# A change to a kernel

A Trainium2 kernel in raw Bass. Each change is traced through the code before it is run; then its result is given, and at the end why.

## The inputs

From the reference program:

~~~python
kernel_name = 'mk_lm_tower_d2_tok_ids256_r4_881ea7'
~~~

The reference program's inputs, by name, type and shape:

~~~text
x: int32 [16, 128]
L0_tok_emb: float32 [64, 128]
L0_tok_W_upd: float32 [128, 128]
L0_tok_b_upd: float32 [128]
L0_tok_W_f: float32 [128, 128]
L0_tok_b_f: float32 [128]
L0_tok_decay_param: float32 [1]
L0_tok_norm_g: float32 [128]
L0_tok_norm_b: float32 [128]
L0_tok_cms_ln_g: float32 [4, 128]
L0_tok_cms_ln_b: float32 [4, 128]
L0_tok_cms_W1: float32 [4, 128, 512]
L0_tok_cms_b1: float32 [4, 512]
L0_tok_cms_W2: float32 [4, 512, 128]
L0_tok_cms_b2: float32 [4, 128]
L0_tok_head_W: float32 [128, 64]
L0_tok_head_b: float32 [64]
L0_attn_slow_W: float32 [1296, 64]
L0_attn_out_W: float32 [64, 256]
L0_attn_ln_g: float32 [64]
L0_attn_ln_b: float32 [64]
L0_ffn_Wr: float32 [64, 8]
L0_ffn_br: float32 [8]
L0_ffn_W1: float32 [8, 64, 128]
L0_ffn_b1: float32 [8, 128]
L0_ffn_W2: float32 [8, 128, 64]
L0_ffn_b2: float32 [8, 64]
L0_ffn_gamma: float32 [64]
L0_ffn_beta: float32 [64]
L1_attn_Wqk: float32 [128, 64]
L1_attn_Wv: float32 [64, 64]
L1_attn_Wpos: float32 [8, 3]
L1_attn_bpos: float32 [8]
L1_attn_Wproj: float32 [64, 64]
L1_attn_bproj: float32 [64]
L1_attn_gating: float32 [8]
L1_ffn_gamma: float32 [64]
L1_ffn_beta: float32 [64]
L1_ffn_Wr: float32 [64, 8]
L1_ffn_br: float32 [8]
L1_ffn_W1: float32 [8, 64, 128]
L1_ffn_b1: float32 [8, 128]
L1_ffn_W2: float32 [8, 128, 64]
L1_ffn_b2: float32 [8, 64]
~~~

## The kernel

This version passes the check below. Parts that the changes do not touch are left out, as marked.

~~~python
from contextlib import ExitStack
import concourse.bass as bass
from concourse import mybir
ALU = mybir.AluOpType
ACT = mybir.ActivationFunctionType
F32 = mybir.dt.float32
I32 = mybir.dt.int32
AX_X = mybir.AxisListType.X
EPS = 1e-5
P = 128
T = 16
DT = 128
NL = 4
VOC = 64
D = 64
NH, DH = 8, 32
HB = NH * DH
E, FF = 8, 128
HD = D // NH
CH = 4
NC = T // CH
NP = 2
TP = T // NP
UP = 2 * NL
# ... lines 25 to 36 left out
class Chain:
    def __init__(self, eng, sem):
        self.eng, self.sem, self.n = eng, sem, 0
    def __call__(self, ins):
        ins.then_inc(self.sem, 1)
        self.n += 1
    def settle(self):
        self.eng.wait_ge(self.sem, self.n)
def pieces(n, step=4):
    return [(r, min(r + step, n)) for r in range(0, n, step)]
def gram_base(t):
# ... lines 48 to 55 stand in the diff
def build(nc, a):
    ROW, NROW = offsets(ROWS)
    COL, NCOL = offsets(COLS)
    with ExitStack() as ctx:
        def sb(name, shape, dt=F32):
            return ctx.enter_context(nc.sbuf_tensor(name, shape, dt))
        def sem(name):
            return ctx.enter_context(nc.semaphore(name))
        bank = [ctx.enter_context(nc.psum_tensor(f"bank{i}", [P, 512], F32)) for i in range(8)]
        rows = sb("rows", [P, NROW])
        cols = sb("cols", [P, NCOL])
        ident = sb("ident", [P, P])
# ... lines 68 to 80 left out
        sloww = sb("sloww", [P, 5 * HB + 2 * NH])
        outw = sb("outw", [P, 2, D])
        wr = [sb(f"wr_{k}", [P, E]) for k in range(2)]
        hsel = sb("hsel", [P, 4])
# ... lines 85 to 87 left out
        def col(name, k=0, parts=P):
            lo = COL[name][0]
            return cols[0:parts, lo + k:lo + k + 1]
        H = sb("H", [P, T, D])
        XN = sb("XN", [P, T, D])
        X = sb("X", [P, T, DT])
# ... lines 94 to 97 left out
        xa = sb("xa", [P, 2, 512])
        G = sb("G", [P, 8, 512])
        decay = sb("decay", [P, 4])
        KT = sb("KT", [P, 4, T, P])
# ... lines 102 to 128 stand in the diff
        keep = KKf[:, 2 * N:3 * N]
        memT = KKf[:, 3 * N:4 * N]
        QQf = QT[:].rearrange("p g t n -> p (g t n)")
        iszero = QQf[:, 0:N]
        RKf = RK[:].rearrange("p t h -> p (t h)")
# ... lines 134 to 136 left out
        UVf = UV[:].rearrange("p t n h -> p (t n h)")
        xn_tok = UVf[:, 4096:5120].rearrange("p (k t d) -> p k t d", k=2, t=CH)
        xb_tok = UVf[:, 5120:7168].rearrange("p (k t d) -> p k t d", k=NC, t=CH)
        xtmp = UVf[:, 0:2048].rearrange("p (t d) -> p t d", t=T)
        G2 = [G[:], KKf[:, 0:4096].rearrange("p (e n) -> p e n", e=E)]
# ... lines 142 to 163 left out
        YB = [X[:].rearrange("p t d -> p (t d)")[:, 1024 * k:1024 * k + 1024].rearrange("p (t d) -> p t d", t=T)
# ... lines 165 to 169 left out
        s = {n: sem(n) for n in """
            load_tok load_rows load_emb load_mlp load_attn load_experts stored
            consts dve_chain act_chain pool_chain
            ln_var ln_rstd decay_exp utab_mm tables_ready u_mm mem_ready x_mm norm_scaled norm_done
# ... lines 174 to 180 stand in the diff
            y_ready f1_norm f_affine
            p_rel p_sub p_exp p_done p_T p_evict gate_exp
            d_norm d_T d_xT d_q d_qd d_k d_kcopy d_v d_vcopy s_mm s_max nm_T aug_ready st_mm p_ready av_mm pos_mm
            comb_done at_T at_xT proj_mm d_add hb_ready
# ... lines 185 to 188 left out
        for p in range(NP):
# ... lines 190 to 208 left out
        def rstd_pool(pool, ch, key, n):
            i = LNI[key]
            k = i % 4
            pool.wait_ge(s["ln_var"], i + 1)
            ch(pool.tensor_scalar(rstd[:, k, 0:n], mv[:, k, 0:n, 1], EPS, None, ALU.add))
            ch.settle()
            pool.tensor_tensor(rstd[:, k, 0:n], rstd[:, k, 0:n], neghalf[:, 0:n], ALU.pow).then_inc(s["ln_rstd"], 1)
# ... lines 216 to 235 left out
        def _(sp):
# ... lines 237 to 243 left out
            sp.dma_start(sloww[0:D], a["sloww"]).then_inc(s["load_attn"], 16)
# ... lines 245 to 253 left out
            for c in range(NC):
                sp.wait_ge(s["out_done"], c + 1)
                sp.dma_start(a["out"][:, CH * c:CH * c + CH, :], H[:, CH * c:CH * c + CH, :]).then_inc(s["stored"], 16)
            sp.wait_ge(s["stored"], 16 * NC)
        @block.gpsimd
        def _(pool):
# ... lines 260 to 288 left out
            pool.affine_select(out=hsel[:], in_=hsel[:], compare_op=ALU.is_ge, fill=0.0, base=DH - 1,
                               pattern=[[DH, 4]], channel_multiplier=-1).then_inc(s["pad"], 1)
            pool.wait_ge(s["load_rows"], 32)
            b2 = row("b2").rearrange("p (l d) -> p l d", l=NL)
            def affine(c):
                rstd_pool(pool, ch, ("norm", c), CH)
                xc = X[:, CH * c:CH * c + CH, :]
                pool.wait_ge(s["norm_scaled"], c + 1)
# ... lines 297 to 300 left out
                pool.tensor_tensor(xc, xc, b, ALU.add).then_inc(s["norm_done"], 1)
            def prepare(w):
                i, c = unit(w)
                rstd_pool(pool, ch, ("tok", w), CH)
# ... lines 305 to 308 left out
                pool.tensor_tensor(xb_tok[:, c], X[:, CH * c:CH * c + CH, :],
                                   b2[:, i, :].unsqueeze(1).broadcast_to([P, CH, DT]), ALU.add).then_inc(s["xb_ready"], 1)
            def keys(t):
# ... lines 312 to 320 stand in the diff
                                   ALU.mult).then_inc(s["a_keys"], 1)
            def products(t):
# ... lines 323 to 332 stand in the diff
                    R = r1_ - r0
                    if i >= 2:
                        pool.wait_ge(s["query_mm"], i - 1)
                    pool.tensor_tensor(PC[:, i % 2, :, 0:R, :], KT[:, 0:2, r0:r1_, :],
                                       QT[:, :, t, :].unsqueeze(2).broadcast_to([P, 2, R, P]),
                                       ALU.mult).then_inc(s["query_p"], 1)
# ... lines 339 to 341 left out
            for v in range(UP):
                if v + 1 < UP:
                    prepare(v + 1)
                if v in (1, 3):
# ... lines 346 to 361 stand in the diff
                    ch(pool.memset(w2f[D:P, 1024:1280], 0.0))
# ... lines 363 to 374 stand in the diff
                rstd_pool(pool, ch, ("f0", c), CH)
            pool.wait_ge(s["x_norm"], 1)
            for k in range(2):
                pool.tensor_tensor(b2x[:, k], eb2[k][:].unsqueeze(1).broadcast_to([P, T, D]),
                                   m16[:].unsqueeze(2).broadcast_to([P, T, D]), ALU.mult).then_inc(s["b2x_ready"], 1)
# ... lines 380 to 390 left out
            pool.tensor_tensor(rel2, rel, rel, ALU.mult).then_inc(s["p_rel"], 1)
            pool.wait_ge(s["w_ready"], 1)
            for c in range(NC):
                for t in range(CH * c, CH * c + CH):
                    if t >= 2:
                        pool.wait_ge(s["x_down"], t - 1)
                    pool.tensor_tensor(w2w[:, t % 2], ew2[0][:], wts[:, t].unsqueeze(2).broadcast_to([P, E, D]),
                                       ALU.mult).then_inc(s["w2w_ready"], 1)
# ... lines 399 to 406 left out
                pool.tensor_tensor(H[:, r, :], H[:, r, :], yb, ALU.add).then_inc(s["f_affine"], 1)
            for c in range(NC):
                rstd_pool(pool, ch, ("d", c), CH)
                r = slice(CH * c, CH * c + CH)
                pool.wait_ge(s["f_affine"], NC)
                pool.wait_ge(s["d_norm"], c + 1)
                pool.tensor_tensor(H[:, r, :], H[:, r, :], row("bproj").unsqueeze(1).broadcast_to([P, CH, D]),
                                   ALU.add).then_inc(s["hb_ready"], 1)
# ... lines 415 to 418 left out
        def _(act):
            ch = Chain(act, s["act_chain"])
            act.wait_ge(s["load_rows"], 32)
            act.activation(decay[:, 0:1], row("decay"), ACT.Exp, scale=-1.0).then_inc(s["decay_exp"], 1)
            def evict_T(w):
# ... lines 424 to 429 left out
                act.activation(xT[:, w % 2, :], bank[0][:], ACT.Identity, bias=col("ln_b", i),
                               scale=col("ln_g", i)).then_inc(s["tok_hT"], 1)
            def gelus(w):
                i, c = unit(w)
                for f in range(4):
# ... lines 435 to 437 left out
                    act.activation(G[:, 4 * (w % 2) + f, :], bank[1 + f % 2][:], ACT.Gelu,
                                   bias=col("b1", 4 * i + f)).then_inc(s["tok_gelu"], 1)
            def head(p):
                for c in (2 * p, 2 * p + 1):
                    act.wait_ge(s["head_T"], c + 1)
                    if c % 2:
                        act.wait_ge(s["head_mm"], c)
                    act.activation(xT[:, 1, :], bank[0][:], ACT.Copy).then_inc(s["head_xT"], 1)
# ... lines 446 to 459 stand in the diff
                act.wait_ge(s["a_qkv"], t + 1)
# ... lines 461 to 467 stand in the diff
                act.wait_ge(s["a_sub"], t + 1)
                act.activation(ker[:, k, :], kdd[:, k, :], ACT.Exp)
# ... lines 470 to 490 stand in the diff
                    act.wait_ge(s["e_sub"], t + 1)
                act.activation(hs[:, t % 2, :], bank[7][:, 0:HB], ACT.Copy).then_inc(s["hs_saved"], 1)
                if t + 1 < T:
                    act.activation(er[:, (t + 1) % 2, :], dd[:, (t + 1) % 2, :], ACT.Exp).then_inc(s["h_exp"], 1)
            def state_T(t):
# ... lines 496 to 498 left out
                act.activation(hsT[:, t % 2, :], bank[0][:, 0:HB], ACT.Copy).then_inc(s["o_evict"], 1)
# ... lines 500 to 520 left out
            def experts(k, c):
# ... lines 522 to 526 left out
                if k == 0:
                    act.activation(dst, src, ACT.Copy).then_inc(s["x_xT"], 1)
                else:
                    act.activation(dst, src, ACT.Identity, bias=col("beta1", parts=D),
                                   scale=col("gamma1", parts=D)).then_inc(s["x_xT"], 1)
            def expert_gelus(k, c):
                x = NC * k + c
                for e in range(E):
# ... lines 535 to 537 left out
                    act.activation(G2[x % 2][:, e, :], bank[2 + e % 2][:], ACT.Gelu,
                                   bias=col(f"eb1{k}", e)).then_inc(s["x_gelu"], 1)
            act.wait_ge(s["mean_mm"], 1)
            act.activation(meanT[:], bank[7][0:D, 0:T], ACT.Copy, scale=1.0 / P).then_inc(s["mean_ready"], 1)
# ... lines 542 to 546 left out
            act.activation(gate[:, 0, :], row("gating"), ACT.Exp, scale=-1.0).then_inc(s["gate_exp"], 1)
            act.wait_ge(s["wT_mm"], 1)
            act.activation(wtsT[:], bank[7][:, 256:384], ACT.Copy).then_inc(s["wT_ready"], 1)
            for g in range(2):
                act.wait_ge(s["p_T"], g + 1)
                act.activation(posT[:, 4 * g:4 * g + 4, :].rearrange("p h n -> p (h n)"), bank[g][:],
                               ACT.Copy).then_inc(s["p_evict"], 1)
# ... lines 554 to 556 left out
            for c in range(NC):
# ... lines 558 to 562 left out
                for h in range(NH):
                    act.activation(qd[0:D, h, :], bank[1][0:D, :], ACT.Copy,
                                   scale=m16[0:D, h:h + 1]).then_inc(s["d_qd"], 1)
# ... lines 566 to 589 left out
            act.activation(wtsT[:], bank[7][:, 256:384], ACT.Copy).then_inc(s["wT_ready"], 1)
# ... lines 591 to 593 left out
        def _(pe):
            mm = nc.tensor.matmul
            pe.wait_ge(s["load_emb"], 64)
            mm(bank[0][0:VOC, 0:DT], embT[:], wupd[:], start=True, stop=True).then_inc(s["utab_mm"], 1)
            pe.wait_ge(s["tables_ready"], 1)
            def embed(c):
                if c >= 2:
                    pe.wait_ge(s["norm_scaled"], c - 1)
# ... lines 602 to 611 left out
                last.then_inc(s["x_mm"], 1)
# ... lines 613 to 619 left out
            def up(w):
                i, c = unit(w)
                pe.wait_ge(s["tok_hT"], w + 1)
                for f in range(4):
                    if 4 * w + f >= 2:
                        pe.wait_ge(s["tok_gelu"], 4 * w + f - 1)
                    mm(bank[1 + f % 2][:], w1[:, i, P * f:P * f + P], xT[:, w % 2, :],
                       start=True, stop=True).then_inc(s["tok_up"], 1)
            def down(w):
                i, c = unit(w)
                pe.wait_ge(s["tok_gelu"], 4 * w + 4)
# ... lines 631 to 637 left out
            def head(p):
                pe.wait_ge(s["tok_add"], UP * (p + 1))
                pe.wait_ge(s["tok_hT"], UP + 1 if p == 0 else 2 * UP)
                if p:
                    pe.wait_ge(s["o_evict"], TP - 1)
                    pe.wait_ge(s["o_add"], TP - 1)
                for c in (2 * p, 2 * p + 1):
                    if c % 2:
                        pe.wait_ge(s["head_xT"], c)
                    for j in range(CH):
                        last = nc.tensor.transpose(bank[0][:, P * j:P * j + P], X[:, CH * c + j, :], ident[:])
                    last.then_inc(s["head_T"], 1)
                    pe.wait_ge(s["head_xT"], c + 1)
                    if c % 2:
                        pe.wait_ge(s["head_add"], c)
                    for j in range(CH):
                        last = mm(bank[3][:, VOC * j:VOC * j + VOC], xT[:, 1, P * j:P * j + P], headw[:],
# ... lines 655 to 705 stand in the diff
                o = bank[4 + t % 2]
                if t >= 2:
                    pe.wait_ge(s["coef_read"], t - 1)
                for j, (r0, r1_) in enumerate(pieces(t)):
# ... lines 710 to 717 stand in the diff
                    i = query_base(t) + j
                    pe.wait_ge(s["query_p"], i + 1)
                    for r in range(r0, r1_):
                        for g in range(2):
                            last = mm(o[:, 256 + 8 * r + 4 * g:256 + 8 * r + 4 * g + 4], PC[:, i % 2, g, r - r0, :],
# ... lines 723 to 747 stand in the diff
                pe.wait_ge(s["tok_hT"], min(UP + t + 3, 2 * UP))
                if t:
                    pe.wait_ge(s["o_evict"], t)
                for n in range(2):
                    last = nc.tensor.transpose(bank[0][:, P * n:P * n + P], hs[:, t % 2, P * n:P * n + P], ident[:])
# ... lines 753 to 777 left out
            for p in range(NP):
                head(p)
                project(p)
# ... lines 781 to 793 stand in the diff
                        down(w)
                    if t:
# ... lines 796 to 806 stand in the diff
            def turn_x(k, c):
                x = NC * k + c
                if x >= 2:
                    pe.wait_ge(s["x_xT"], x - 1)
                src = XN if k == 0 else YB[0]
                for j in range(CH):
                    last = tr(bank[x % 2][0:D, P * j:P * j + P], src[:, CH * c + j, :], ident[:])
                last.then_inc(s["x_T"], 1)
            def expert_up(k, c):
                x = NC * k + c
# ... lines 817 to 840 left out
            def bias(k):
                tr(bank[7][:, 256:384], wts[:].rearrange("p t e -> p (t e)"), ident[:]).then_inc(s["wT_mm"], 1)
# ... lines 843 to 848 left out
            pe.wait_ge(s["x_norm"], NC)
# ... lines 850 to 853 left out
            mm(bank[7][0:T, 64:64 + E], meanT[:], wr[0][0:D], start=True, stop=True).then_inc(s["logit_mm"], 1)
            pe.wait_ge(s["r_prob"], 1)
            mm(bank[7][0:T, 96:96 + E], ones[0:T, 0:T], rout[0:T, 0, :], start=True, stop=True).then_inc(s["load_mm"], 1)
# ... lines 857 to 966 left out
        def _(dve):
# ... lines 968 to 990 left out
            dve.tensor_tensor(embf[:], emb[:], row("b_f", parts=VOC), ALU.add).then_inc(s["tables_ready"], 1)
            def embed(c):
                dve.wait_ge(s["u_mm"], c + 1)
                dve.tensor_tensor_scan(memT[:, 512 * c:512 * c + 512], keep[:, 512 * c:512 * c + 512],
                                       bank[4 + c % 2][:], 0.0, ALU.mult, ALU.add).then_inc(s["mem_ready"], 1)
                dve.wait_ge(s["x_mm"], c + 1)
                tiles = [bank[6 + c % 2][:, DT * j:DT * j + DT] for j in range(CH)]
                norm_stats(dve, ch, ("norm", c), tiles)
                norm_apply(dve, ("norm", c), tiles, [xtmp[:, CH * c + j, :] for j in range(CH)])\
                    .then_inc(s["norm_scaled"], 1)
# ... lines 1001 to 1010 left out
            def unit_norm(w):
                if w >= 2:
                    dve.wait_ge(s["tok_T"], w - 1)
                norm_apply(dve, ("tok", w), unit_tiles(w), [xn_tok[:, w % 2, j, :] for j in range(CH)])\
                    .then_inc(s["tok_norm"], 1)
            def add(w):
# ... lines 1017 to 1019 left out
                dve.tensor_tensor(X[:, CH * c:CH * c + CH, :], bank[3][:].rearrange("p (t d) -> p t d", t=CH),
                                  xb_tok[:, c], ALU.add).then_inc(s["tok_add"], 1)
            def head(p):
                for c in (2 * p, 2 * p + 1):
                    dve.wait_ge(s["head_mm"], c + 1)
                    dve.tensor_tensor(H[:, CH * c:CH * c + CH, :],
                                      bank[3][:, 0:CH * VOC].rearrange("p (t d) -> p t d", t=CH),
                                      row("head_b").unsqueeze(1).broadcast_to([P, CH, VOC]), ALU.add).then_inc(s["head_add"], 1)
            hd = "p (h j) -> p h j"
            def rk_max(t):
                k = t % 2
                b6 = bank[6 if t % 2 == 0 else 3]
                dve.wait_ge(s["a_qkv"], t + 1)
# ... lines 1033 to 1038 stand in the diff
                ch(dve.tensor_copy(beta[:, t].rearrange("p n h -> p (n h)"), b6[:, HB:HB + 16]))
                ch.settle()
                dve.tensor_tensor(kdd[:, k, :].rearrange(hd, h=NH), rk,
                                  mx[:, k, :].unsqueeze(2).broadcast_to([P, NH, DH]), ALU.subtract).then_inc(s["a_sub"], 1)
            def tile_sums(t):
                k = t % 2
                bt = beta[:, t].rearrange("p n h -> p (n h)")
                dve.wait_ge(s["a_acts"], t + 1)
                ch(dve.scalar_tensor_tensor(out=e1[:, k, :], in0=e1[:, k, :], scalar=1.0, in1=r1[:, k, :],
                                            op0=ALU.min, op1=ALU.add))
                dve.wait_ge(s["a_rexp"], t + 1)
                ch(dve.tensor_scalar(bt, bt, 1.0, None, ALU.add))
                ch(dve.tensor_reduce(smallv[:, 2 + k, 16:24], ker[:, k, :].rearrange(hd, h=NH), AX_X, ALU.add))
                ch.settle()
                ch(dve.tensor_reduce(smallv[:, 2 + k, 0:16], e1[:, k, :].rearrange(hd, h=2 * NH), AX_X, ALU.add))
                ch(dve.reciprocal(bt, bt))
                if t >= 2:
                    dve.wait_ge(s["a_keys"], t - 1)
                ch.settle()
                dve.reciprocal(smallv[:, k, 0:24], smallv[:, 2 + k, 0:24]).then_inc(s["a_elu"], 1)
            def project(p):
                for c in (2 * p, 2 * p + 1):
                    r = range(CH * c, CH * c + CH)
                    dve.wait_ge(s["head_add"], c + 1)
                    norm_stats(dve, ch, ("a1", c), [H[:, t, :] for t in r])
                    ch(norm_apply(dve, ("a1", c), [H[:, t, :] for t in r], [XN[:, t, :] for t in r]))
# ... lines 1065 to 1089 stand in the diff
                                  mx[:, t % 2, :].unsqueeze(2).broadcast_to([P, NH, DH]), ALU.subtract).then_inc(s["e_sub"], 1)
            def query_sum(t):
                if t:
                    dve.wait_ge(s["h_exp"], t)
                ch(dve.tensor_reduce(smallv[:, 4, 0:NH], er[:, t % 2, :].rearrange(hd, h=NH), AX_X, ALU.add))
                ch.settle()
                ch(dve.reciprocal(smallv[:, 5, 0:NH], smallv[:, 4, 0:NH]))
# ... lines 1097 to 1139 stand in the diff
                if t % CH == 0:
                    dve.wait_ge(s["a_hx"], t // CH + 1)
                dve.wait_ge(s["o_mm"], t + 1)
                dve.tensor_tensor(H[:, t, :], bank[3][:, 0:D], H[:, t, :], ALU.add).then_inc(s["o_add"], 1)
# ... lines 1144 to 1146 left out
            unit_norm(0)
            for v in range(UP):
                if v + 1 < UP:
                    unit_stats(v + 1)
                    unit_norm(v + 1)
                if v in (1, 3):
                    embed(2 + v // 2)
                add(v)
            unit_stats(UP)
            unit_norm(UP)
            for p in range(NP):
                head(p)
                project(p)
                dve.wait_ge(s["a_keys"], TP * (p + 1))
# ... lines 1161 to 1166 stand in the diff
                    query_sub(TP)
            out_add(T - 1)
            sub, mul, plus = ALU.subtract, ALU.mult, ALU.add
            tt = dve.tensor_tensor
# ... lines 1171 to 1174 left out
            for c in range(NC):
                r = range(CH * c, CH * c + CH)
                dve.wait_ge(s["o_add"], CH * c + CH)
                norm_stats(dve, ch, ("f0", c), [H[:, t, :] for t in r])
                norm_apply(dve, ("f0", c), [H[:, t, :] for t in r], [XN[:, t, :] for t in r]).then_inc(s["x_norm"], 1)
# ... lines 1180 to 1291 left out
            for c in range(NC):
# ... lines 1293 to 1327 left out
                hc = H[:, CH * c:CH * c + CH, :]
# ... lines 1329 to 1360 left out
            for c in range(NC):
# ... lines 1362 to 1368 left out
                hc = H[:, CH * c:CH * c + CH, :]
# ... lines 1370 to 1423 left out
~~~

## The check

Each version is built for the chip and then run in the instruction-level simulator with its race detector on. The run must end, and the outputs must be finite and agree with the reference within bounds. A version can fail by a data race, a semaphore race, a deadlock, NaN or inf, wrong values, a read of memory that it has not written, or a refusal by the build. The simulator fills memory that was never written with NaN and refuses most reads of bytes that still belong to an earlier tile.

## Change 1, to the kernel above

~~~diff
--- before.py
+++ after.py
@@ -48,8 +48,23 @@
     return sum(len(pieces(i)) for i in range(t))
 def query_base(t):
     return sum(len(pieces(i + 1)) for i in range(t))
-def upd_count(t):
-    return gram_base(t) + query_base(t)
+def combos():
+    out = []
+    for p in range(NP):
+        first, end = TP * p, TP * p + TP
+        if p:
+            out += [("held", first, r0, r1) for r0, r1 in pieces(first, 2)]
+        for t in range(first, end):
+            out += [("fast", t, r0, r1) for r0, r1 in pieces(t + 1)]
+            if t + 1 < end:
+                out += [("held", t + 1, r0, r1) for r0, r1 in pieces(t + 1, 2)]
+            out += [("rec", t, r0, r1) for r0, r1 in pieces(t + 1)]
+    return out
+COMBOS = combos()
+def combos_of(kind, t):
+    return [(i, r0, r1) for i, (k, s, r0, r1) in enumerate(COMBOS) if k == kind and s == t]
+def summed(kind, t):
+    return combos_of(kind, t)[-1][0] + 1
 def unit(w):
     p, v = divmod(w, UP)
     return v // 2, 2 * p + v % 2
@@ -102,27 +117,29 @@
         QT = sb("QT", [P, 2, T, P])
         RK = sb("RK", [P, T, HB])
         UV = sb("UV", [P, T, 2, HB])
-        PB = sb("PB", [P, 2, 4, 2 * HB])
+        PB = sb("PB", [P, 4, 4 * HB])
         PC = sb("PC", [P, 2, 2, 4, P])
         PD = sb("PD", [P, 4, HB])
-        CZ = sb("CZ", [P, T, 2, NH])
+        CG = sb("CG", [P, 2, T, 2, NH])
+        CQ = sb("CQ", [P, 2, T, NH])
+        CR = sb("CR", [P, T, NH])
         beta = sb("beta", [P, T, 2, NH])
         er = sb("er", [P, 2, HB])
         dd = sb("dd", [P, 2, HB])
         hs = sb("hs", [P, 2, HB])
         hsT = sb("hsT", [P, 2, HB])
-        e1 = PB[:, 0, 0:2, :]
-        r1 = PB[:, 0, 2:4, :]
+        PBf = PB[:].rearrange("p k n -> p (k n)")
+        e1, r1 = (PBf[:, 1024 * k:1024 * k + 1024].rearrange("p (k n) -> p k n", k=2) for k in range(2))
+        ker, kdd = (PBf[:, 2048 + 512 * k:2560 + 512 * k].rearrange("p (k n) -> p k n", k=2) for k in range(2))
         PCf = PC[:].rearrange("p k g r n -> p (k g r n)")
-        kq = PCf[:, 0:1024].rearrange("p (k n) -> p k n", k=2)
-        ker = PCf[:, 1024:1536].rearrange("p (k n) -> p k n", k=2)
-        kdd = PCf[:, 1536:2048].rearrange("p (k n) -> p k n", k=2)
+        kq = PCf.rearrange("p (k n) -> p k n", k=4)
         smallv = sb("smallv", [P, 8, 32])
         mx = sb("mx", [P, 2, 8])
-        def gram_buf(t, i):
+        PF = KT[:, 2].rearrange("p t n -> p (t n)").rearrange("p (k g r n) -> p k g r n", k=2, g=2, r=4)
+        def rec_products(t, j):
             if t < TP:
-                return KT[:, :, TP + 4 * (i % 2):TP + 4 * (i % 2) + 4, :]
-            return G[:, 4 * (i % 2):4 * (i % 2) + 4, :].rearrange("p g (r n) -> p g r n", r=4)
+                return KT[:, 3].rearrange("p t n -> p (t n)")[:, 1024 * j:1024 * j + 1024].rearrange("p (r n) -> p r n", r=4)
+            return G[:, 2 * j:2 * j + 2, :].rearrange("p g n -> p (g n)").rearrange("p (r n) -> p r n", r=4)
         KKf = KT[:].rearrange("p g t n -> p (g t n)")
         tok = KKf[:, 0:N].bitcast(I32)
         onehot = KKf[0:VOC, N:2 * N]
@@ -174,7 +191,7 @@
             xb_ready tok_norm tok_T tok_hT tok_up tok_gelu tok_down tok_add
             head_T head_xT head_mm head_add
             a_norm a_hx a_T a_oT a_qkv a_acts a_sub a_rexp a_elu a_keys fm_T fm_done pad
-            gram_p gram_mm query_p query_mm coef_mm coef_read upd_p upd_mm acc_done h_exp e_sub hs_saved
+            gram_p gram_mm rec_p rec_read query_p query_mm coef_read upd_p upd_mm acc_done h_exp e_sub hs_saved
             o_T o_evict o_mm o_add
             masks b2x_ready x_norm mean_mm mean_ready logit_mm r_sub r_exp r_prob load_mm r_spread
             spread_mm w_ready wT_mm wT_ready bias_mm base_ready w2w_ready x_T x_xT x_up x_gelu x_down y_read
@@ -312,9 +329,9 @@
                 k = t % 2
                 hd = "p (h j) -> p h j"
                 pool.wait_ge(s["a_elu"], t + 1)
-                if t >= 2:
-                    pool.wait_ge(s["fm_T"], 2 * (t - 1) - 1)
-                ch(pool.tensor_tensor(kq[:, k, :].rearrange(hd, j=DH), e1[:, k, :].rearrange(hd, j=DH),
+                if t >= 4:
+                    pool.wait_ge(s["fm_T"], t - 3)
+                ch(pool.tensor_tensor(kq[:, t % 4, :].rearrange(hd, j=DH), e1[:, k, :].rearrange(hd, j=DH),
                                       smallv[:, k, 0:16].unsqueeze(2).broadcast_to([P, 2 * NH, DH]), ALU.mult))
                 pool.tensor_tensor(RK[:, t, :].rearrange(hd, j=DH), ker[:, k, :].rearrange(hd, j=DH),
                                    smallv[:, k, 16:24].unsqueeze(2).broadcast_to([P, NH, DH]),
@@ -323,10 +340,14 @@
                 for j, (r0, r1_) in enumerate(pieces(t)):
                     i = gram_base(t) + j
                     R = r1_ - r0
+                    if t >= 2 and t != TP and j < len(pieces(t - 1)):
+                        pool.wait_ge(s["rec_read"], gram_base(t - 1) + j + 1)
+                    pool.tensor_tensor(rec_products(t, j)[:, 0:R, :], RK[:, r0:r1_, :],
+                                       RK[:, t, :].unsqueeze(1).broadcast_to([P, R, HB]), ALU.mult).then_inc(s["rec_p"], 1)
                     if i >= 2:
                         pool.wait_ge(s["gram_mm"], i - 1)
-                    pool.tensor_tensor(gram_buf(t, i)[:, :, 0:R, :], KT[:, :, r0:r1_, :],
-                                       KT[:, :, t, :].unsqueeze(2).broadcast_to([P, 4, R, P]),
+                    pool.tensor_tensor(PF[:, i % 2, :, 0:R, :], KT[:, 0:2, r0:r1_, :],
+                                       KT[:, 0:2, t, :].unsqueeze(2).broadcast_to([P, 2, R, P]),
                                        ALU.mult).then_inc(s["gram_p"], 1)
                 for j, (r0, r1_) in enumerate(pieces(t + 1)):
                     i = query_base(t) + j
@@ -346,16 +367,15 @@
                     affine(2 + v // 2)
             prepare(UP)
             for p in range(NP):
+                for c in (2 * p, 2 * p + 1):
+                    rstd_pool(pool, ch, ("a1", c), CH)
+                    rstd_pool(pool, ch, ("a2", c), CH)
+                    hc = H[:, CH * c:CH * c + CH, :]
+                    pool.wait_ge(s["a_norm"], c + 1)
+                    pool.tensor_tensor(hc, hc, XN[:, CH * c:CH * c + CH, :], ALU.add).then_inc(s["a_hx"], 1)
                 for t in range(TP * p, TP * p + TP):
-                    if t % CH == 0:
-                        c = t // CH
-                        rstd_pool(pool, ch, ("a1", c), CH)
-                        rstd_pool(pool, ch, ("a2", c), CH)
-                        hc = H[:, CH * c:CH * c + CH, :]
-                        pool.wait_ge(s["a_norm"], c + 1)
-                        pool.tensor_tensor(hc, hc, XN[:, CH * c:CH * c + CH, :], ALU.add).then_inc(s["a_hx"], 1)
                     keys(t)
-                pool.wait_ge(s["fm_done"], 2 * TP * (p + 1))
+                pool.wait_ge(s["fm_done"], TP * (p + 1))
                 if p:
                     pool.wait_ge(s["tok_down"], 2 * UP)
                     pool.wait_ge(s["a_keys"], 2 * TP)
@@ -363,12 +383,17 @@
                     ch.settle()
                     pool.memset(w1f[D:P, 0:2048], 0.0).then_inc(s["pad"], 1)
                     pool.wait_ge(s["pad"], 2)
-                products(TP * p)
+                    products(TP)
+                    products(TP + 1)
+                else:
+                    pool.wait_ge(s["a_keys"], TP)
+                    products(0)
+                    products(1)
                 for t in range(TP * p, TP * p + TP):
                     if p == 0 and t + 1 < UP:
                         prepare(UP + t + 1)
-                    if (t + 1) % TP:
-                        products(t + 1)
+                    if t + 2 < TP * p + TP:
+                        products(t + 2)
             pool.wait_ge(s["load_experts"], 16 * 12)
             pool.wait_ge(s["masks"], 2)
             for c in range(NC):
@@ -446,14 +471,9 @@
             def qkv_bank(t, j):
                 return bank[(4, 5, 6)[j] if t % 2 == 0 else (1, 2, 3)[j]]
             def turned(t):
-                act.wait_ge(s["fm_T"], 2 * t + 1)
-                if t == TP:
-                    act.wait_ge(s["gram_mm"], gram_base(TP))
+                act.wait_ge(s["fm_T"], t + 1)
                 ch(act.activation(QT[:, :, t, :], bank[0][:, 0:HB].rearrange("p (g n) -> p g n", g=2), ACT.Copy))
                 act.activation(KT[:, 0:2, t, :], bank[0][:, HB:].rearrange("p (g n) -> p g n", g=2),
-                               ACT.Copy).then_inc(s["fm_done"], 1)
-                act.wait_ge(s["fm_T"], 2 * t + 2)
-                act.activation(KT[:, 2:4, t, :], bank[0][:, 0:HB].rearrange("p (g n) -> p g n", g=2),
                                ACT.Copy).then_inc(s["fm_done"], 1)
             def tile_acts(t):
                 k = t % 2
@@ -461,7 +481,7 @@
                 if t >= 2:
                     act.wait_ge(s["a_keys"], t - 1)
                 if t == TP:
-                    act.wait_ge(s["upd_mm"], upd_count(TP))
+                    act.wait_ge(s["upd_mm"], summed("rec", TP - 1))
                 act.activation(e1[:, k, :], qkv_bank(t, 0)[:], ACT.Exp)
                 act.activation(r1[:, k, :], qkv_bank(t, 0)[:], ACT.Relu)
                 act.activation(UV[:, t].rearrange("p n h -> p (n h)"), qkv_bank(t, 1)[:], ACT.Copy).then_inc(s["a_acts"], 1)
@@ -470,21 +490,17 @@
                 bt = beta[:, t].rearrange("p n h -> p (n h)")
                 act.activation(bt, bt, ACT.Exp, scale=-1.0).then_inc(s["a_rexp"], 1)
             def project(p):
-                for t in range(TP * p, TP * p + TP):
-                    if t % CH == 0:
-                        c = t // CH
-                        act.wait_ge(s["a_T"], c + 1)
-                        if c >= 2:
-                            act.wait_ge(s["a_qkv"], CH * (c - 1))
-                        act.activation(xa[0:D, c % 2, :], bank[0][0:D, :], ACT.Identity, bias=col("aln_b", parts=D),
-                                       scale=col("aln_g", parts=D)).then_inc(s["a_oT"], 1)
-                    tile_acts(t)
-                    if t % CH:
-                        turned(t - 1)
-                    if t % CH == CH - 1:
-                        turned(t)
+                for c in (2 * p, 2 * p + 1):
+                    act.wait_ge(s["a_T"], c + 1)
+                    act.activation(xa[0:D, c % 2, :], bank[0][0:D, :], ACT.Identity, bias=col("aln_b", parts=D),
+                                   scale=col("aln_g", parts=D)).then_inc(s["a_oT"], 1)
+                for v in range(TP + 2):
+                    if v < TP:
+                        tile_acts(TP * p + v)
+                    if v >= 2:
+                        turned(TP * p + v - 2)
             def state(t):
-                act.wait_ge(s["upd_mm"], upd_count(t + 1))
+                act.wait_ge(s["upd_mm"], summed("rec", t))
                 if t >= 2:
                     act.wait_ge(s["o_T"], t - 1)
                 if t + 1 < T:
@@ -655,51 +671,47 @@
                                   start=True, stop=True)
                     last.then_inc(s["head_mm"], 1)
             def keys_T(t):
-                k = t % 2
                 pe.wait_ge(s["a_keys"], t + 1)
                 if t:
-                    pe.wait_ge(s["fm_done"], 2 * t)
+                    pe.wait_ge(s["fm_done"], t)
                 for g in range(4):
-                    last = nc.tensor.transpose(bank[0][:, P * g:P * g + P], kq[:, k, P * g:P * g + P], ident[:])
-                last.then_inc(s["fm_T"], 1)
-                pe.wait_ge(s["fm_done"], 2 * t + 1)
-                for g in range(2):
-                    last = nc.tensor.transpose(bank[0][:, P * g:P * g + P], RK[:, t, P * g:P * g + P], ident[:])
+                    last = nc.tensor.transpose(bank[0][:, P * g:P * g + P], kq[:, t % 4, P * g:P * g + P], ident[:])
                 last.then_inc(s["fm_T"], 1)
             def project(p):
                 if p == 0:
                     pe.wait_ge(s["load_attn"], 32)
                     pe.wait_ge(s["pad"], 1)
-                for t in range(TP * p, TP * p + TP):
-                    c = t // CH
-                    if t % CH == 0:
-                        pe.wait_ge(s["a_norm"], c + 1)
-                        if t:
-                            pe.wait_ge(s["fm_done"], 2 * t)
-                        if t % TP == 0:
-                            pe.wait_ge(s["head_xT"], 2 * p + 2)
-                            pe.wait_ge(s["head_add"], 2 * p + 2)
-                            pe.wait_ge(s["tok_gelu"], 4 * (UP + 1) if p == 0 else 8 * UP)
-                            pe.wait_ge(s["x_mm"], NC)
-                            pe.wait_ge(s["norm_scaled"], NC)
-                            if p:
-                                pe.wait_ge(s["acc_done"], TP)
-                                pe.wait_ge(s["coef_read"], TP)
-                        for j in range(CH):
-                            last = nc.tensor.transpose(bank[0][0:D, P * j:P * j + P], X[:, t + j, 0:D], ident[:])
-                        last.then_inc(s["a_T"], 1)
-                        pe.wait_ge(s["a_oT"], c + 1)
-                    if t % TP >= 2:
-                        pe.wait_ge(s["a_acts"], t - 1)
-                        pe.wait_ge(s["a_sub"], t - 1)
-                    o = xa[:, c % 2, P * (t % CH):P * (t % CH) + P]
-                    mm(qkv_bank(t, 0)[:], o, sloww[:, 0:512], start=True, stop=True)
-                    mm(qkv_bank(t, 1)[:], o, sloww[:, 512:1024], start=True, stop=True)
-                    mm(qkv_bank(t, 2)[:, 0:HB + 16], o, sloww[:, 1024:], start=True, stop=True).then_inc(s["a_qkv"], 1)
-                    if t % CH:
-                        keys_T(t - 1)
-                    if t % CH == CH - 1:
-                        keys_T(t)
+                pe.wait_ge(s["head_xT"], 2 * p + 2)
+                pe.wait_ge(s["head_add"], 2 * p + 2)
+                pe.wait_ge(s["tok_gelu"], 4 * (UP + 1) if p == 0 else 8 * UP)
+                pe.wait_ge(s["x_mm"], NC)
+                pe.wait_ge(s["norm_scaled"], NC)
+                if p:
+                    pe.wait_ge(s["acc_done"], TP)
+                    pe.wait_ge(s["coef_read"], TP)
+                for c in (2 * p, 2 * p + 1):
+                    pe.wait_ge(s["a_norm"], c + 1)
+                    if c:
+                        pe.wait_ge(s["a_oT"], c)
+                    for j in range(CH):
+                        last = nc.tensor.transpose(bank[0][0:D, P * j:P * j + P], X[:, CH * c + j, 0:D], ident[:])
+                    last.then_inc(s["a_T"], 1)
+                for v in range(TP + 2):
+                    t = TP * p + v
+                    if v < TP:
+                        if v % CH == 0:
+                            pe.wait_ge(s["a_oT"], t // CH + 1)
+                        if v >= 2:
+                            pe.wait_ge(s["a_acts"], t - 1)
+                            pe.wait_ge(s["a_sub"], t - 1)
+                        o = xa[:, t // CH % 2, P * (t % CH):P * (t % CH) + P]
+                        mm(qkv_bank(t, 0)[:], o, sloww[:, 0:512], start=True, stop=True)
+                        mm(qkv_bank(t, 1)[:], o, sloww[:, 512:1024], start=True, stop=True)
+                        mm(qkv_bank(t, 2)[:, 0:HB + 16], o, sloww[:, 1024:], start=True, stop=True).then_inc(s["a_qkv"], 1)
+                    if v == 2:
+                        pe.wait_ge(s["a_oT"], 2 * p + 2)
+                    if v >= 2:
+                        keys_T(t - 2)
             def qkv_bank(t, j):
                 return bank[(4, 5, 6)[j] if t % 2 == 0 else (1, 2, 3)[j]]
             def coefficients(t):
@@ -710,8 +722,8 @@
                     i = gram_base(t) + j
                     pe.wait_ge(s["gram_p"], i + 1)
                     for r in range(r0, r1_):
-                        for g in range(4):
-                            last = mm(o[:, 16 * r + 4 * g:16 * r + 4 * g + 4], gram_buf(t, i)[:, g, r - r0, :], hsel[:],
+                        for g in range(2):
+                            last = mm(o[:, 8 * r + 4 * g:8 * r + 4 * g + 4], PF[:, i % 2, g, r - r0, :], hsel[:],
                                       start=True, stop=True)
                     last.then_inc(s["gram_mm"], 1)
                 for j, (r0, r1_) in enumerate(pieces(t + 1)):
@@ -723,25 +735,23 @@
                                       hsel[:], start=True, stop=True)
                     last.then_inc(s["query_mm"], 1)
             def held(t):
-                for j, (r0, r1_) in enumerate(pieces(t)):
-                    i = upd_count(t) + j
+                for i, r0, r1_ in combos_of("held", t):
                     pe.wait_ge(s["upd_p"], i + 1)
-                    if j == 0 and t > 1:
+                    if r0 == 0 and t > 1:
                         pe.wait_ge(s["acc_done"], t)
                     for r in range(r0, r1_):
-                        last = mm(bank[6][:], ident[:], PB[:, i % 2, r - r0, :], start=(r == 0), stop=(r == t - 1))
+                        last = mm(bank[6][:], ident[:], PB[:, i % 4, 512 * (r - r0):512 * (r - r0) + 512],
+                                  start=(r == 0), stop=(r == t - 1))
                     last.then_inc(s["upd_mm"], 1)
-            def read_out(t):
-                for j, (r0, r1_) in enumerate(pieces(t + 1)):
-                    i = upd_count(t) + len(pieces(t)) + j
+            def read_out(kind, t):
+                for i, r0, r1_ in combos_of(kind, t):
                     pe.wait_ge(s["upd_p"], i + 1)
-                    if j == 0 and t > 0:
+                    if kind == "fast" and r0 == 0 and t > 0:
                         pe.wait_ge(s["hs_saved"], t)
                         pe.wait_ge(s["e_sub"], t)
                     for r in range(r0, r1_):
-                        for n in range(2):
-                            last = mm(bank[7][:, 0:HB], ident[:], PB[:, i % 2, r - r0, HB * n:HB * n + HB],
-                                      start=(r == 0 and n == 0), stop=(r == t and n == 1))
+                        last = mm(bank[7][:, 0:HB], ident[:], PB[:, i % 4, HB * (r - r0):HB * (r - r0) + HB],
+                                  start=(kind == "fast" and r == 0), stop=(kind == "rec" and r == t))
                     last.then_inc(s["upd_mm"], 1)
             def state_T(t):
                 pe.wait_ge(s["hs_saved"], t + 1)
@@ -781,13 +791,18 @@
                 pe.wait_ge(s["a_acts"], TP * (p + 1))
                 pe.wait_ge(s["a_sub"], TP * (p + 1))
                 coefficients(TP * p)
+                coefficients(TP * p + 1)
+                if p:
+                    held(TP)
                 for t in range(TP * p, TP * p + TP):
                     w = UP + t
-                    held(t)
+                    read_out("fast", t)
                     if p == 0 and w + 1 < 2 * UP:
                         if t >= 2:
                             pe.wait_ge(s["o_evict"], t - 1)
                         turn(w + 1)
+                    if (t + 1) % TP:
+                        held(t + 1)
                     if p == 0:
                         if t >= 2:
                             pe.wait_ge(s["o_add"], t - 1)
@@ -796,11 +811,11 @@
                         state_T(t - 1)
                     if p == 0 and w + 1 < 2 * UP:
                         up(w + 1)
-                    if (t + 1) % TP:
-                        coefficients(t + 1)
+                    if t + 2 < TP * p + TP:
+                        coefficients(t + 2)
                     if t:
                         out_projection(t - 1)
-                    read_out(t)
+                    read_out("rec", t)
             state_T(T - 1)
             out_projection(T - 1)
             tr = nc.tensor.transpose
@@ -1033,6 +1048,7 @@
                 if t >= 2:
                     dve.wait_ge(s["a_rexp"], t - 1)
                 if t == TP:
+                    dve.wait_ge(s["upd_mm"], summed("rec", TP - 1))
                     dve.wait_ge(s["query_mm"], query_base(TP))
                 rk = b6[:, 0:HB].rearrange(hd, h=NH)
                 ch(dve.tensor_reduce(mx[:, k, :], rk, AX_X, ALU.max))
@@ -1065,25 +1081,54 @@
                     ch.settle()
                     norm_stats(dve, ch, ("a2", c), [XN[:, t, :] for t in r])
                     norm_apply(dve, ("a2", c), [XN[:, t, :] for t in r], [X[:, t, 0:D] for t in r]).then_inc(s["a_norm"], 1)
-                    for t in r:
-                        rk_max(t)
-                        if t % CH:
-                            tile_sums(t - 1)
-                    tile_sums(r[-1])
-            n_p = 0
-            def combine(coef, r0, r1_):
-                nonlocal n_p
-                if n_p >= 2:
-                    dve.wait_ge(s["upd_mm"], n_p - 1)
-                R = r1_ - r0
-                ins = dve.tensor_tensor(PB[:, n_p % 2, 0:R, :].rearrange("p r (g j) -> p (r g) j", g=2 * NH),
-                                        UV[:, r0:r1_].rearrange("p r n (h j) -> p (r n h) j", h=NH),
-                                        coef[:, 16 * r0:16 * r1_].unsqueeze(2).broadcast_to([P, R * 2 * NH, DH]), ALU.mult)
-                ins.then_inc(s["upd_p"], 1)
-                n_p += 1
+                for t in range(TP * p, TP * p + TP):
+                    rk_max(t)
+                    if t % TP:
+                        tile_sums(t - 1)
+                tile_sums(TP * p + TP - 1)
+            def combine(kind, t):
+                for i, r0, r1_ in combos_of(kind, t):
+                    if i >= 4:
+                        dve.wait_ge(s["upd_mm"], i - 3)
+                    R = r1_ - r0
+                    if kind == "held":
+                        out = PB[:, i % 4, 0:R * 2 * HB].rearrange("p (g j) -> p g j", j=DH)
+                        u = UV[:, r0:r1_].rearrange("p r n (h j) -> p (r n h) j", h=NH)
+                        co = CG[:, t % 2, r0:r1_].rearrange("p r n h -> p (r n h)").unsqueeze(2).broadcast_to([P, R * 2 * NH, DH])
+                    else:
+                        out = PB[:, i % 4, 0:R * HB].rearrange("p (r h j) -> p r h j", r=R, h=NH)
+                        u = UV[:, r0:r1_, 0 if kind == "fast" else 1].rearrange("p r (h j) -> p r h j", h=NH)
+                        co = CQ[:, t % 2, r0:r1_] if kind == "fast" else CR[:, r0:r1_]
+                        co = co.unsqueeze(3).broadcast_to([P, R, NH, DH])
+                    dve.tensor_tensor(out, u, co, ALU.mult).then_inc(s["upd_p"], 1)
+            def take_coefficients(t):
+                for j, (r0, r1_) in enumerate(pieces(t)):
+                    dve.wait_ge(s["rec_p"], gram_base(t) + j + 1)
+                    dve.tensor_reduce(CG[:, t % 2, r0:r1_, 1, :],
+                                      rec_products(t, j)[:, 0:r1_ - r0, :].rearrange("p r (g j) -> p r g j", g=NH),
+                                      AX_X, ALU.add).then_inc(s["rec_read"], 1)
+                dve.wait_ge(s["query_mm"], query_base(t + 1))
+                if t:
+                    ch(dve.tensor_copy(CG[:, t % 2, 0:t, 0, :], bank[4 + t % 2][:, 0:8 * t].rearrange("p (r h) -> p r h", h=NH)))
+                dve.tensor_copy(CQ[:, t % 2, 0:t + 1, :],
+                                bank[4 + t % 2][:, 256:256 + 8 * (t + 1)].rearrange("p (r h) -> p r h", h=NH))\
+                    .then_inc(s["coef_read"], 1)
+                dve.wait_ge(s["coef_read"], t + 1)
+                dve.wait_ge(s["rec_read"], gram_base(t + 1))
+                ch.settle()
+            def updates(t):
+                uv = UV[:, t].rearrange("p n h -> p (n h)")
+                if t:
+                    dve.wait_ge(s["upd_mm"], summed("held", t))
+                    ch(dve.tensor_tensor(uv, uv, bank[6][:], ALU.subtract))
+                    ch.settle()
+                ut = uv.rearrange("p (g j) -> p g j", j=DH)
+                dve.tensor_tensor(ut, ut, beta[:, t].rearrange("p n h -> p (n h)").unsqueeze(2)
+                                  .broadcast_to([P, 2 * NH, DH]), ALU.mult).then_inc(s["acc_done"], 1)
+                dve.wait_ge(s["acc_done"], t + 1)
             def query_sub(t):
                 h = bank[7][:, 0:HB].rearrange(hd, h=NH)
-                dve.wait_ge(s["upd_mm"], upd_count(t))
+                dve.wait_ge(s["upd_mm"], summed("rec", t - 1))
                 ch(dve.tensor_reduce(mx[:, t % 2, :], h, AX_X, ALU.max))
                 ch.settle()
                 dve.tensor_tensor(dd[:, t % 2, :].rearrange(hd, h=NH), h,
@@ -1097,43 +1142,33 @@
             def step(t, p):
                 w = UP + t
                 k = t % 2
+                if t % TP:
+                    query_sub(t)
+                combine("fast", t)
                 if p == 0 and t + 1 < UP:
                     unit_stats(w + 1)
-                if t % TP:
-                    query_sub(t)
-                dve.wait_ge(s["query_mm"], query_base(t + 1))
-                for r0, r1_ in pieces(t):
-                    combine(bank[4 + k], r0, r1_)
-                if p == 0 and t + 1 < UP:
-                    unit_norm(w + 1)
-                dve.tensor_copy(CZ[:, 0:t + 1, 0, :], bank[4 + k][:, 256:256 + 8 * (t + 1)].rearrange("p (r h) -> p r h", h=NH))\
-                    .then_inc(s["coef_read"], 1)
+                if (t + 1) % TP:
+                    take_coefficients(t + 1)
+                    if p == 0 and t + 1 < UP:
+                        unit_norm(w + 1)
+                    combine("held", t + 1)
                 query_sum(t)
                 for r0, r1_ in pieces(t + 1):
                     R = r1_ - r0
                     ch(dve.tensor_tensor(PD[:, 0:R, :], RK[:, r0:r1_, :],
                                          er[:, k, :].unsqueeze(1).broadcast_to([P, R, HB]), ALU.mult))
                     ch.settle()
-                    ch(dve.tensor_reduce(CZ[:, r0:r1_, 1, :], PD[:, 0:R, :].rearrange("p r (g j) -> p r g j", g=NH),
+                    ch(dve.tensor_reduce(CR[:, r0:r1_, :], PD[:, 0:R, :].rearrange("p r (g j) -> p r g j", g=NH),
                                          AX_X, ALU.add))
                     ch.settle()
-                ch(dve.tensor_tensor(CZ[:, 0:t + 1, 1, :], CZ[:, 0:t + 1, 1, :],
+                ch(dve.tensor_tensor(CR[:, 0:t + 1, :], CR[:, 0:t + 1, :],
                                      smallv[:, 5, 0:NH].unsqueeze(1).broadcast_to([P, t + 1, NH]), ALU.mult))
                 if p == 0:
                     add(w)
-                ut = UV[:, t].rearrange("p n (h j) -> p (n h) j", h=NH)
-                if t:
-                    dve.wait_ge(s["upd_mm"], n_p)
-                    ch(dve.tensor_tensor(UV[:, t].rearrange("p n h -> p (n h)"), UV[:, t].rearrange("p n h -> p (n h)"),
-                                         bank[6][:], ALU.subtract))
-                    ch.settle()
-                dve.tensor_tensor(ut, ut, beta[:, t].rearrange("p n h -> p (n h)").unsqueeze(2)
-                                  .broadcast_to([P, 2 * NH, DH]), ALU.mult).then_inc(s["acc_done"], 1)
-                dve.wait_ge(s["acc_done"], t + 1)
-                dve.wait_ge(s["coef_read"], t + 1)
-                ch.settle()
-                for r0, r1_ in pieces(t + 1):
-                    combine(CZ[:].rearrange("p r n h -> p (r n h)"), r0, r1_)
+                ch.settle()
+                combine("rec", t)
+                if (t + 1) % TP:
+                    updates(t + 1)
                 if t:
                     out_add(t - 1)
             def out_add(t):
@@ -1161,6 +1196,10 @@
                 if p == 0:
                     ch(dve.memset(er[:, 0, :], 1.0))
                     ch.settle()
+                take_coefficients(TP * p)
+                if p:
+                    combine("held", TP)
+                updates(TP * p)
                 for t in range(TP * p, TP * p + TP):
                     step(t, p)
                 if p == 0:
~~~

### Trace

1. Hunks in order.
- `combos()`, `combos_of` and `summed` replace `upd_count`.
- `PB` becomes `[P, 4, 1024]`, `CZ` splits into `CG`/`CQ`/`CR`, and `e1,r1,ker,kdd` move to `PBf`. `kq` fills `PC` with 4 slots, `PF` is `KT[:,2]`, and `rec_products` is `KT[:,3]` or `G`.
- Semaphores `rec_p` and `rec_read` replace `coef_mm`.
- Pool `keys` and `products` change, and `products` runs two steps ahead.
- ACT `turned` gives one `fm_done` per tile, and `project` is skewed by 2.
- PE changes `keys_T`, `project`, `coefficients` (banks 4/5), `held` (bank 6, steps of 2) and `read_out` fast/rec (bank 7).
- DVE gets `combine`, `take_coefficients`, `updates` and a reordered `step`.

2. Combination order. `COMBOS` gives fast t, held t+1, rec t, and for p=1 first held 8. DVE issues `combine("fast", t)`, `combine("held", t + 1)`, `combine("rec", t)`, with held 8 before the p=1 loop. PE issues the same order. By hand: fast0 is i=0, held1 is 1, rec0 is 2, fast1 is 3, held2 is 4, rec1 is 5. `summed("rec",0)`=3 and `summed("held",1)`=2. held 0 is empty and `updates(0)` skips it through `if t:`. The counts agree.

3. PB slots. Is slot `i % 4` free? Write i=4 waits `upd_mm` 1, so combination 0 has been consumed. Sizes: held is at most 2·512=1024 and fast is at most 4·256=1024, both equal to a slot. PE reads `512*(r-r0)` or `HB*(r-r0)`, matching each layout.

4. PB against the projection. `e1,r1` take 0..2047 and `ker,kdd` take 2048..3071 of 4096. In p=0 DVE combines only after `a_keys` 8, when Pool has read the last e1 and ker. In p=1 ACT at t=8 waits `summed("rec", 7)`, and DVE waits the same before writing kdd. Both entries close.

5. kq in PC. `keys(t)` writes slot t%4 after `fm_T` t-3: for t=4 that is 1, the transpose of tile 0. Queries overwrite PC only after `fm_done` 8 (16 for p=1). `keys(8)` needs `a_elu` 9, which follows DVE's `query_mm` wait at t=8, so all p=0 query reads are over.

6. fm_done count. After the edit one increment remains in `turned`, on the second copy, so 16 in total. `keys_T(t)` waits t, and Pool waits 8 and 16. The dropped `gram_mm` wait guarded KT columns 8..15 as a product buffer; products now live in `KT[:,2]`, which ACT no longer writes.

7. Bank 0 and xa. Transposes for c=1 wait `a_oT` 1, and v=2 waits `a_oT` 2 before `keys_T(0)`. For p=1, `a_oT` 2 is already met, but `head_xT` 4 covers bank 0. The removed `a_qkv` wait guarded xa: is slot 0 still read when ACT writes c=2? ACT needs `a_T` 3, carried by a PE transpose queued after every p=0 qkv matmul. The Trainium skill's TensorE page says matmuls complete in program order, which closes this.

8. Skewed projection, cycle hunt at a middle trip t=5. PE qkv(5) needs `a_acts` 4 and `a_sub` 4. keys_T(3) then needs `a_keys` 4, from keys(3), from tile_sums(3), which DVE issues after rk_max(4), needing `a_qkv` 5, already given. ACT tile_acts(5) needs `a_keys` 4 and not keys_T(3), then `a_sub` 6 from rk_max(5), whose `a_rexp` 4 is from tile_acts(3). turned(3) follows. The final trips v=8,9 only drain. There is no cycle.

9. LN order: DVE and Pool both do a1,a2 of the first chunk, then of the second. That is the same sequence as before, and each apply consumes its rstd. `LNI` itself is left out.

10. Product buffers. `rec_products(t,j)` for t<8 has j≤1, 2048 elements of `KT[:,3]`. For t=15 there are 4 pieces in G, `2*j:2*j+2` up to 8. Reuse: t=2, j=0 waits `rec_read` gram_base(1)+1=1, DVE's reduce of t=1. t=5, j=1 is first use. t=8 moves to G, after `tok_down` 16. t=9, j=2 is first use. `PF` is 2·2·4·128=2048; piece i waits `gram_mm` i-1. keep and memT, the earlier owners, are finished by `x_mm` and `norm_scaled` before PE's projection. RK is read by Pool after `a_keys` 8 or 16.

11. Coefficients. PE writes keys at 8r+4g with g<2, and DVE copies `0:8*t` as (r h) into n=0. The reduce of RK products gives n=1, the old columns 8..15. Queries at 256 go to CQ. Bank 4+t%2 rewrite waits `coef_read` t-1: at t=2 that is 1, so take(0) is done; at t=9 it is 8, all p=0 takes. Before combine, DVE waits `coef_read` t+1, `rec_read` gram_base(t+1) and the chain, which matters because the VectorE page says the DRAIN does not make a same-engine read-after-write safe.

12. UV values. held t+1 and fast t need UV up to t final: `updates(t)` ran in step t-1 (before the step loop for t=0 and t=8) and ended with `wait acc_done t+1`. `updates(t+1)` waits `summed("held", t+1)` before reading bank 6. CR is settled before `combine("rec")`. The numbers equal the old sum of both halves.

13. Banks 6 and 7. held(t) with t>1 waits `acc_done` t, so DVE has read bank 6; held(1) follows `a_sub` 8. fast t starts bank 7 once at r=0 after `hs_saved` t and `e_sub` t. held uses another bank, so the rec matmuls with start=False still accumulate, ending with stop at r=t. ACT reads bank 7 into hs after `e_sub` t+1, so DVE and ACT do not meet in bank 7; for t=15 there is no DVE reader.

14. Step cycles, p=0, t=1. DVE: fast1, stats, take(2), norm, held2, add, rec1, updates(2). take(2) needs coefficients(2), issued in PE step 0 before rec0, fed by Pool products(2) after prepare(9), whose stats came in DVE step 0. products(2) needs `rec_read` 1 from take(1), also step 0. PE turn(10) needs the norm, which DVE issues before held2. PE down(9) precedes rec1, and add(9) precedes combine rec. Last: t=7 has no take or held, and query_sub(8) closes p=0. p=1: coefficients(9) needs products(9), which needs take(8), which needs only products(8) and coefficients(8). No cycle; the ACT main loop and `out_projection` are left out.

15. Operands. Fast combine has three free dims in each operand, as the Pool product does. Only one DVE input is from PSUM in `updates`. SBUF grows by 640 floats (2.5 KiB); the total cannot be formed. Left-out aliases of PB or PC keep the same byte counts.

16. Weighing. Nothing printed fails. The riskiest new access is Pool's overwrite of `rec_products(t, j)`, closed by the wait on `rec_read` gram_base(t-1)+j+1; next is the split bank 7 group, closed by start only in fast. The residual risk is space and unseen lines. The forecast is a pass.

Verdict before the run: it passes the check (chance of passing: 85 in 100).

### Result

The version passed the check.

## Why change 1 passed

A near version deadlocked:

~~~text
DeadlockException: Deadlock detected!
simulate(): machine quiescent with 41 timeline(s) still parked — deadlock:
  core 0 I-1946: parked on SemWait { wait: SyncWait { sync_type: semaphore, id: 133, ant_name: Some("a_norm"), wait_mode: sem_ge_imm, wait_value: Some(2), wait_reg: None }, receive_overhead_ns: 12 }
  core 0 I-214: parked on SemWait { wait: SyncWait { sync_type: semaphore, id: 141, ant_name: Some("a_elu"), wait_mode: sem_ge_imm, wait_value: Some(1), wait_reg: None }, receive_overhead_ns: 35 }
[cut]
~~~

From that version to this one:

~~~diff
--- before.py
+++ after.py
@@ -368,12 +368,11 @@
             prepare(UP)
             for p in range(NP):
+                for c in (2 * p, 2 * p + 1):
+                    rstd_pool(pool, ch, ("a1", c), CH)
+                    rstd_pool(pool, ch, ("a2", c), CH)
+                    hc = H[:, CH * c:CH * c + CH, :]
+                    pool.wait_ge(s["a_norm"], c + 1)
+                    pool.tensor_tensor(hc, hc, XN[:, CH * c:CH * c + CH, :], ALU.add).then_inc(s["a_hx"], 1)
                 for t in range(TP * p, TP * p + TP):
-                    if t % CH == 0:
-                        c = t // CH
-                        rstd_pool(pool, ch, ("a1", c), CH)
-                        rstd_pool(pool, ch, ("a2", c), CH)
-                        hc = H[:, CH * c:CH * c + CH, :]
-                        pool.wait_ge(s["a_norm"], c + 1)
-                        pool.tensor_tensor(hc, hc, XN[:, CH * c:CH * c + CH, :], ALU.add).then_inc(s["a_hx"], 1)
                     keys(t)
                 pool.wait_ge(s["fm_done"], TP * (p + 1))
@@ -1083,9 +1082,9 @@
                     norm_stats(dve, ch, ("a2", c), [XN[:, t, :] for t in r])
                     norm_apply(dve, ("a2", c), [XN[:, t, :] for t in r], [X[:, t, 0:D] for t in r]).then_inc(s["a_norm"], 1)
-                    for t in r:
-                        rk_max(t)
-                        if t % CH:
-                            tile_sums(t - 1)
-                    tile_sums(r[-1])
+                for t in range(TP * p, TP * p + TP):
+                    rk_max(t)
+                    if t % TP:
+                        tile_sums(t - 1)
+                tile_sums(TP * p + TP - 1)
             def combine(kind, t):
                 for i, r0, r1_ in combos_of(kind, t):
~~~

The easiest place to break is the entry to `project`. PE now transposes both chunks before any qkv matmul, so its second trip waits `a_norm` at `c + 1`, which is 2 for p=0. That holds because DVE finishes both norm chunks before its first `rk_max`. The line `for t in range(TP * p, TP * p + TP):` now stands outside the chunk loop. Pool likewise does `rstd_pool` for both chunks before `keys(t)`.

The near version kept `rk_max` and `keys` inside each chunk. I-1946 is parked on `a_norm` 2, likely PE's second transpose block. DVE could not supply that increment: its `rk_max(0)` needs `a_qkv` 1, which PE issues only after both blocks. I-214 is parked on `a_elu` 1, likely Pool's `keys(0)`, and the increment comes from `tile_sums(0)` behind that same stall.

With the DVE order alone changed, Pool would sit at `keys(0)` before the second chunk's `rstd_pool`, which the second norm presumably needs; that is not run. The rule comes from the code: an increment that a queue waits for must stand, in its supplier's order, ahead of any wait that only the waiting queue's later work can meet. The message agrees.

On a chip. No chip run of this version is shown, and a pass in the simulator leaves that open.

The trace in hindsight. The forecast was right. Steps 8 and 9 come nearest to deciding it, but neither closes the entry: step 8 begins at "a middle trip t=5", and step 9 matches the DVE and Pool norm order without setting it against PE's wait for `a_norm` 2 before `a_qkv` 1. Recounted, `a_norm` reaches 2 before `rk_max(0)` waits, so the entry holds. Step 9 left `LNI` open, step 14 the ACT loop and `out_projection`, step 15 the SBUF total (growth 896 - 256 = 640 floats is right). The pass settles these for the check only.

To carry over. When one engine's loop is regrouped to take all chunks before its first product, run the first trip of every peer queue and confirm that each reaches the last chunk's increment before it waits on that product.
